# A change to a kernel

A Trainium2 kernel in raw Bass. Each change is traced through the code before it is run; then its result is given, and at the end why.

## The inputs

From the reference program:

~~~python
kernel_name = 'mk_adj_preln_d2_adj_512_28f7ba'
~~~

The reference program's inputs, by name, type and shape:

~~~text
x: float32 [128, 128, 512]
adj: float32 [128, 128]
L0_gnn_b: float32 [128]
L1_gnn_Wq: float32 [512, 512]
L1_gnn_bq: float32 [512]
L1_gnn_Wk: float32 [512, 512]
L1_gnn_bk: float32 [512]
L1_gnn_Wv: float32 [512, 512]
L1_gnn_bv: float32 [512]
~~~

## The kernel

This version passes the check below. Parts that the changes do not touch are left out, as marked.

~~~python
from contextlib import ExitStack
import numpy as np
import concourse.bass as bass
from concourse import mybir
ALU = mybir.AluOpType
ACT = mybir.ActivationFunctionType
F32 = mybir.dt.float32
F16 = mybir.dt.float16
U32 = mybir.dt.uint32
AX = mybir.AxisListType
P = 128
H, HD = 8, 64
GROUP = 4
RING = 8
H_SCALE = 2.0 ** 11
W_SCALE = 2.0 ** 14
P_SCALE = 2.0 ** -21
BIAS_SHARE = 2.0 ** -8
EXP_BITS = 0x7F800000
LOAD_AHEAD, MOMENTS_AHEAD, NORM_AHEAD, PREP_AHEAD, X1_AHEAD = 8, 6, 5, 4, 1
ATTN_BEHIND, OUT_BEHIND = 5, 6
def graph_layers(nc, x, adj, b0, wq, bq, wk, bk, wv, bv, out):
    B, N, D = x.shape
    assert N == P and D == H * HD and B % (2 * GROUP) == 0
    KC = D // P
    VW = HD + 1
    VP = HD + 2
    with ExitStack() as ctx:
# ... lines 29 to 32 left out
        def sem(name):
            return ctx.enter_context(nc.semaphore(name))
        ident = sb("ident", [P, P])
        ones = sb("ones", [P, P])
        adj_sb = sb("adj_sb", [P, P])
        mask8 = sb("mask8", [P, P])
        adjT = sb("adjT", [P, 2, P], F16)
        w_raw = sb("w_raw", [P, 3, KC, D])
        w16 = sb("w16", [P, 3, 2, KC, D], F16)
        bqk = sb("bqk", [P, 2, KC])
        b0_col = sb("b0_col", [P, 1])
        bv_rows = sb("bv_rows", [P, D])
        peak = sb("peak", [P, 4])
        peak_all = sb("peak_all", [P, 4])
        peak_min = sb("peak_min", [P, 4])
        pow2 = sb("pow2", [P, 4])
        pow2_inv = sb("pow2_inv", [P, 4])
        pow2_inv15 = sb("pow2_inv15", [P, 4])
        pow2_invx = sb("pow2_invx", [P, 4])
        up = sb("up", [P, 4])
        down = sb("down", [P, 4])
        undo = sb("undo", [P, 3])
        redo = sb("redo", [P, 2])
        score_scale = sb("score_scale", [P, 1])
        bqk_peak = sb("bqk_peak", [P, 2])
        w_peak = sb("w_peak", [P, 2])
        bqk_up = sb("bqk_up", [P, 2, KC])
# ... lines 60 to 65 left out
        y = sb("y", [P, 2, D])
        stats = sb("stats", [P, 2, 6])
        mean_var = sb("mean_var", [P, 2, 2])
        var_eps = sb("var_eps", [P, 2, 1])
        inv_std = sb("inv_std", [P, 2, 1])
        h_mul = sb("h_mul", [P, 2, 2])
        h_add = sb("h_add", [P, 2, 1])
        h32 = sb("h32", [P, 2, D])
        h16 = sb("h16", [P, 4, 2, D], F16)
        hT = sb("hT", [P, 2, 2, KC, GROUP, P], F16)
        a_max = sb("a_max", [P, RING, 1])
        c_col = sb("c_col", [P, RING, 1])
        qk32 = sb("qk32", [P, 2, GROUP * P])
        qkT = sb("qkT", [P, 2, 2, 2, KC, GROUP, P], F16)
        v16 = sb("v16", [P, 2, 2, GROUP, H, VP], F16)
        masked = sb("masked", [P, H, P])
        row_max = sb("row_max", [P, H])
        shifted = sb("shifted", [P, H, P])
        probs = sb("probs", [P, H, P])
        probsT = sb("probsT", [P, 2, H, P], F16)
        inv_sum = sb("inv_sum", [P, 2, H // 2])
        out_scale = sb("out_scale", [P, 2, H // 2])
        attn = sb("attn", [P, 2, D])
        proj = ps("proj", [P, 4, 512])
        A_BANK, V_BANK = 2, 3
        sc = ps("sc", [P, 2, 512])
        o_ps = ps("o_ps", [P, 2, 512])
# ... lines 93 to 101 stand in the diff
        hT_done = [sem(f"hT_done{i}") for i in range(GROUP)]
        a_ready, a_evac = sem("a_ready"), sem("a_evac")
        qk_ready, qk_evac, qk_head_done, qk_rest_done = sem("qk_ready"), sem("qk_evac"), sem("qk_head_done"), sem("qk_rest_done")
        v_ready, v_head_done, v_evac = sem("v_ready"), sem("v_head_done"), sem("v_evac")
        s_ready, masked_done, max_done, shifted_done, probs_done = (
            sem("s_ready"), sem("masked_done"), sem("max_done"), sem("shifted_done"), sem("probs_done"))
        pt_ready, pt_head_done, pt_evac = sem("pt_ready"), sem("pt_head_done"), sem("pt_evac")
        o_ready, inv_sum_done, out_scale_done, o_evac = sem("o_ready"), sem("inv_sum_done"), sem("out_scale_done"), sem("o_evac")
        c_done, xc_done, x1_done, y_done = sem("c_done"), sem("xc_done"), sem("x1_done"), sem("y_done")
        def wait(eng, s, count):
            if not isinstance(count, int) or count > 0:
                eng.wait_ge(s, count)
        def in_range(base, k):
# ... lines 115 to 127 stand in the diff
            for k in range(RING):
                slot(B - RING, k)
        block = ctx.enter_context(nc.Block())
        @block.sync
        def _(sp):
            def load(base, k):
                if in_range(base, k):
                    wait(sp, x1_done, base + k - RING + 1)
                    sp.dma_start(x_in[:, k % RING, :], x[base + k, :, :]).then_inc(x_loaded[k % RING], 16)
            def store(base, k):
                if in_range(base, k):
                    sp.wait_ge(y_done, base + k + 1)
# ... lines 140 to 153 stand in the diff
                    sp.dma_start_transpose(
                        hT[:, k // GROUP % 2, :, :, k % GROUP, :].rearrange("p s c n -> p (s c) n"),
                        h16[:, k % 4, :, :].rearrange("p s n -> p (s n)")).then_inc(hT_done[k % GROUP], 16)
            def slot(base, k):
                store(base, k - OUT_BEHIND)
                if isinstance(base, int) and in_range(base, k + PREP_AHEAD):
                    sp.wait_ge(h_rest_done, base + k + PREP_AHEAD + 1)
                    wait(sp, v_ready, base + k - k % GROUP)
                transpose(base, k + PREP_AHEAD)
                load(base, k + LOAD_AHEAD)
            for k in range(PREP_AHEAD):
                sp.wait_ge(h_rest_done, k + 1)
                transpose(0, k)
            slots(sp, slot)
            for k in range(-OUT_BEHIND, 0):
                store(B, k)
            for k in range(2):
                sp.wait_ge(y_stored[k], 16 * (B // 2))
        @block.gpsimd
        def _(pool):
            pool.memset(ident[:, :], 0.0).then_inc(ident_step, 1)
            pool.memset(minus_half[:, :], -0.5).then_inc(pool_const, 1)
            pool.memset(eps[:, :], 1e-5).then_inc(pool_const, 1)
            pool.memset(plus_minus[:, 0:1], H_SCALE).then_inc(pool_const, 1)
            pool.memset(plus_minus[:, 1:2], -H_SCALE).then_inc(pool_const, 1)
            pool.wait_ge(ident_step, 1)
            pool.affine_select(out=ident[:, :], in_=ident[:, :], compare_op=ALU.not_equal, fill=1.0, base=0,
                               pattern=[[-1, P]], channel_multiplier=1).then_inc(ident_step, 1)
            pool.wait_ge(pool_const, 4)
            def norm_scales(base, k):
                if in_range(base, k):
                    r = k % 2
                    m = base + k
                    pool.wait_ge(mv_done, m + 1)
                    pool.tensor_tensor(var_eps[:, r, :], mean_var[:, r, 1:2], eps[:, :], ALU.add).then_inc(norm_step, 1)
                    pool.wait_ge(norm_step, 3 * m + 1)
                    pool.tensor_tensor(inv_std[:, r, :], var_eps[:, r, :], minus_half[:, :],
                                       ALU.pow).then_inc(norm_step, 1)
                    pool.wait_ge(norm_step, 3 * m + 2)
                    wait(pool, h_head_done, m - 1)
                    wait(pool, h32_done, m - 1)
                    pool.tensor_tensor(h_mul[:, r, :], inv_std[:, r, :].to_broadcast([P, 2]), plus_minus[:, :],
                                       ALU.mult).then_inc(norm_step, 1)
                    pool.wait_ge(norm_step, 3 * m + 3)
                    pool.tensor_tensor(h_add[:, r, :], mean_var[:, r, 0:1], h_mul[:, r, 1:2],
                                       ALU.mult).then_inc(norm_done, 1)
            def rest(base, k):
                if in_range(base, k):
                    pool.wait_ge(h32_done, base + k + 1)
                    pool.wait_ge(h_head_done, base + k + 1)
                    if in_range(base, k - 4):
                        pool.wait_ge(a_ready, base + k - 3)
                        wait_transposed(pool, base, k - 4)
                    pool.tensor_tensor(h16[:, k % 4, 1, :], h32[:, k % 2, :], h16[:, k % 4, 0, :],
                                       ALU.subtract).then_inc(h_rest_done, 1)
            def finish(base, k):
                if in_range(base, k):
                    m = base + k
                    pool.wait_ge(o_evac, m + 1)
                    pool.wait_ge(x1_done, m + 1)
                    wait(pool, y_stored[k % 2], (m - k % 2) * 8)
                    pool.tensor_tensor(y[:, k % 2, :], attn[:, k % 2, :], x1[:, k % RING, :],
                                       ALU.add).then_inc(y_done, 1)
            def add_c(base, k):
                if in_range(base, k):
                    m = base + k
                    wait(pool, y_done, m - RING + 1)
                    wait(pool, x1_done, m)
                    pool.tensor_tensor(xbv[:, :], x_in[:, k % RING, :], bv_rows[:, :], ALU.add).then_inc(xc_done, 1)
                    pool.wait_ge(xc_done, m + 1)
                    pool.wait_ge(c_done, m + 1)
                    pool.tensor_tensor(x1[:, k % RING, :], xbv[:, :],
                                       c_col[:, k % RING, :].to_broadcast([P, D]), ALU.add).then_inc(x1_done, 1)
            def qk_rest(base, k, u):
                if in_range(base, k):
                    count = 2 * (base + k) + u % 2 + 1
                    pool.wait_ge(qk_evac, count)
# ... lines 231 to 247 stand in the diff
                rest(base, k + NORM_AHEAD)
                qk_rest(base, k, u)
# ... lines 250 to 256 stand in the diff
        def _(act):
            def normalise(base, k):
                if in_range(base, k):
                    m = base + k
                    act.wait_ge(norm_done, m + 1)
                    wait(act, h_rest_done, m - 1)
                    if in_range(base, k - 4):
                        act.wait_ge(a_ready, m - 3)
                        wait_transposed(act, base, k - 4)
                    args = dict(scale=h_mul[:, k % 2, 0:1], bias=h_add[:, k % 2, :])
                    nc.scalar.activation(h32[:, k % 2, :], x_in[:, k % RING, :], ACT.Relu, **args).then_inc(h32_done, 1)
                    nc.scalar.activation(h16[:, k % 4, 0, :], x_in[:, k % RING, :], ACT.Relu, **args).then_inc(h_head_done, 1)
# ... lines 269 to 274 stand in the diff
                    nc.scalar.activation(qk_place(k, u, 0), place, ACT.Identity, scale=P_SCALE, bias=bias).then_inc(qk_head_done, 1)
                    wait(act, qk_rest_done, count - 2)
                    nc.scalar.activation(qk32[:, u % 2, :], place, ACT.Identity, scale=P_SCALE, bias=bias).then_inc(qk_evac, 1)
            def v_head(base, k):
                if in_range(base, k):
                    act.wait_ge(v_ready, base + k + 1)
                    nc.scalar.activation(v16[:, 0, k // GROUP % 2, k % GROUP, :, 0:HD],
                                         proj[:, V_BANK, :].rearrange("p (h d) -> p h d", d=HD),
                                         ACT.Copy, scale=P_SCALE).then_inc(v_head_done, 1)
            def exps(base, k):
                if in_range(base, k):
                    m = base + k
                    act.wait_ge(shifted_done, m + 1)
                    wait(act, pt_ready, m)
                    nc.scalar.activation(probs[:, :, :], shifted[:, :, :], ACT.Exp, scale=HD ** -0.5).then_inc(probs_done, 1)
            def probs_head(base, k, banks=sc):
                if in_range(base, k):
                    m = base + k
# ... lines 293 to 316 stand in the diff
                u = 2 * (k % GROUP)
                v_head(base, k - 1)
                c_of(base, k + X1_AHEAD)
                normalise(base, k + NORM_AHEAD)
                qk_out(base, k, u)
# ... lines 322 to 332 stand in the diff
        def _(dve):
            def stats_of(base, k):
                if in_range(base, k):
                    m = base + k
                    dve.wait_ge(x_loaded[k % RING], 16 * 1 + (m - k % RING) * 2)
                    nc.vector.bn_stats(stats[:, k % 2, :], x_in[:, k % RING, :]).then_inc(bn_done, 1)
            def moments_wait(base, k):
                if in_range(base, k):
                    dve.wait_ge(bn_done, base + k + 1)
                    wait(dve, norm_done, base + k - 1)
            def moments_of(base, k):
                if in_range(base, k):
                    nc.vector.bn_aggr(mean_var[:, k % 2, :], stats[:, k % 2, :]).then_inc(mv_done, 1)
            def adjacency_out(base, k):
                if in_range(base, k):
                    m = base + k
                    dve.wait_ge(a_ready, m + 1)
                    wait(dve, c_done, m - RING + 1)
                    nc.vector.tensor_reduce(a_max[:, k % RING, :], proj[:, A_BANK, :], AX.X, ALU.max).then_inc(a_evac, 1)
            def v_rest(base, k):
                if in_range(base, k):
                    dve.wait_ge(v_head_done, base + k + 1)
                    nc.vector.scalar_tensor_tensor(
                        v16[:, 1, k // GROUP % 2, k % GROUP, :, 0:HD],
                        proj[:, V_BANK, :].rearrange("p (h d) -> p h d", d=HD), P_SCALE,
                        v16[:, 0, k // GROUP % 2, k % GROUP, :, 0:HD], ALU.mult, ALU.subtract).then_inc(v_evac, 1)
            def probs_rest(base, k, banks=sc):
# ... lines 360 to 373 stand in the diff
                    nc.vector.tensor_reduce(row_max[:, :], masked[:, :, :], AX.X, ALU.max).then_inc(max_done, 1)
                    dve.wait_ge(max_done, m + 1)
                    wait(dve, probs_done, m)
                    nc.vector.tensor_tensor(shifted[:, :, :], masked[:, :, :],
                                            row_max[:, :].unsqueeze(2).to_broadcast([P, H, P]), ALU.subtract).then_inc(shifted_done, 1)
            def attention_out(base, k):
                if in_range(base, k):
                    m = base + k
                    dve.wait_ge(o_ready, m + 1)
                    nc.vector.reciprocal(inv_sum[:, :, :], o_view[:, :, :, HD]).then_inc(inv_sum_done, 1)
                    dve.wait_ge(inv_sum_done, m + 1)
                    nc.vector.tensor_scalar(out_scale[:, :, :], inv_sum[:, :, :], undo[:, 2:3], None,
                                            ALU.mult).then_inc(out_scale_done, 1)
                    dve.wait_ge(out_scale_done, m + 1)
                    wait(dve, y_done, m - 1)
                    nc.vector.tensor_tensor(attn[:, k % 2, :].rearrange("p (t h d) -> p t h d", t=2, d=HD),
# ... lines 390 to 454 stand in the diff
                attention_out(base, k - OUT_BEHIND)
                stats_of(base, k + MOMENTS_AHEAD)
                moments_wait(base, k + MOMENTS_AHEAD)
# ... lines 458 to 472 stand in the diff
            def adjacency(base, k):
                if in_range(base, k):
                    pe.wait_ge(h_rest_done, base + k + 1)
                    wait(pe, a_evac, base + k)
                    for i, (s, t) in enumerate(PAIRS):
                        last = nc.tensor.matmul(proj[:, A_BANK, :], adjT[:, s, :], h16[:, k % 4, t, :],
                                                start=(i == 0), stop=(i == 2))
                    last.then_inc(a_ready, 1)
            def qk_chunk(base, k, u):
                if in_range(base, k):
# ... lines 483 to 488 stand in the diff
                        for i, (s, t) in enumerate(PAIRS):
                            last = nc.tensor.matmul(proj[:, u % 2, :], w16[:, j, s, c, col * P:(col + 1) * P],
                                                    hT[:, k // GROUP % 2, t, c, :, :].rearrange("p g n -> p (g n)"),
                                                    start=(c == 0 and i == 0), stop=(c == KC - 1 and i == 2))
# ... lines 493 to 498 stand in the diff
                            last = nc.tensor.matmul(proj[:, V_BANK, :], hT[:, k // GROUP % 2, s, c, k % GROUP, :],
                                                    w16[:, 2, t, c, :], start=(c == 0 and i == 0),
                                                    stop=(c == KC - 1 and i == 2))
                    last.then_inc(v_ready, 1)
            def scores(base, k, banks=sc, in_tail=False):
                if in_range(base, k):
                    m = base + k
                    pe.wait_ge(qk_rest_done, 2 * (m - k % GROUP + GROUP))
                    if not in_tail:
                        wait(pe, pt_evac, m)
                    for c in range(KC):
                        for i, (s, t) in enumerate(PAIRS):
                            for half in range(2):
                                rows = slice(half * HD, half * HD + HD)
                                last = nc.tensor.matmul(banks[:, half, c * P:(c + 1) * P],
                                                        qkT[rows, k // GROUP % 2, s, 0, c, k % GROUP, :],
                                                        qkT[rows, k // GROUP % 2, t, 1, c, k % GROUP, :],
                                                        start=(i == 0), stop=(i == 2))
                    last.then_inc(s_ready, 1)
            def probs_transposed(base, k, banks=sc):
                if in_range(base, k):
                    pe.wait_ge(probs_done, base + k + 1)
                    for i in range(H):
                        last = nc.tensor.transpose(banks[:, i // 4, i % 4 * P:(i % 4 + 1) * P], probs[:, i, :], ident[:, :])
                    last.then_inc(pt_ready, 1)
            def probs_times_v(base, k):
                if in_range(base, k):
                    m = base + k
                    pe.wait_ge(pt_evac, m + 1)
                    pe.wait_ge(v_evac, m + 1)
                    wait(pe, o_evac, m)
                    for h in range(H):
                        for i, (s, t) in enumerate(PAIRS):
                            w = HD if t else VW
                            last = nc.tensor.matmul(o_view[:, h // 4, h % 4, 0:w], probsT[:, s, h % 2 * 4 + h // 2, :],
                                                    v16[:, t, k // GROUP % 2, k % GROUP, h, 0:w],
                                                    start=(i == 0), stop=(i == 2))
                    last.then_inc(o_ready, 1)
            pe.wait_ge(ident_step, 2)
            pe.wait_ge(adj_loaded, 16)
            nc.tensor.transpose(proj[:, A_BANK, 0:P], adj_sb[:, :], ident[:, :]).then_inc(adjT_ready, 1)
# ... lines 540 to 546 stand in the diff
                qk_chunk(base, k, u)
                qk_chunk(base, k, u + 1)
                probs_transposed(base, k - ATTN_BEHIND)
                adjacency(base, k + PREP_AHEAD)
                v_rows(base, k)
                probs_times_v(base, k - ATTN_BEHIND)
# ... lines 553 to 564 stand in the diff
    import concourse.bacc as _bacc
    from concourse.bass_utils import run_bass_kernel_spmd as _run
    nc = _bacc.Bacc("TRN2", target_bir_lowering=False, num_devices=1)
    arrays, args = {}, []
    for name in _INS:
        a = np.ascontiguousarray(inputs[name])
        arrays[f"in_{name}"] = a
        args.append(nc.dram_tensor(f"in_{name}", a.shape, mybir.dt.from_np(a.dtype), kind="ExternalInput").ap())
    out = nc.dram_tensor("out_x", inputs["x"].shape, F32, kind="ExternalOutput").ap()
    graph_layers(nc, *args, out)
    r = _run(nc, [arrays], core_ids=[0])
    return r.results[0]["out_x"]
~~~

## The check

Each version is built for the chip and then run in the instruction-level simulator with its race detector on. The run must end, and the outputs must be finite and agree with the reference within bounds. A version can fail by a data race, a semaphore race, a deadlock, NaN or inf, wrong values, a read of memory that it has not written, or a refusal by the build. The simulator fills memory that was never written with NaN and refuses most reads of bytes that still belong to an earlier tile.

## Change 1, to the kernel above

~~~diff
--- before.py
+++ after.py
@@ -93,9 +93,12 @@
         o_view = o_ps[:, :, 0:H // 2 * VW].rearrange("p t (h e) -> p t h e", e=VW)
         x_loaded = [sem(f"x_loaded{i}") for i in range(RING)]
         y_stored = [sem(f"y_stored{i}") for i in range(2)]
-        adj_loaded, w_loaded, bias_loaded = sem("adj_loaded"), sem("w_loaded"), sem("bias_loaded")
+        adj_loaded, bias_loaded = sem("adj_loaded"), sem("bias_loaded")
+        w_loaded = [sem(f"w_loaded{j}") for j in range(3)]
         ident_step, pool_const = sem("ident_step"), sem("pool_const")
         peak_done, peak_all_done, scale_step, scale_done = sem("peak_done"), sem("peak_all_done"), sem("scale_step"), sem("scale_done")
+        w_peak_done, down_done, undo_done, redo_done, bias_done, score_scale_done = (
+            sem("w_peak_done"), sem("down_done"), sem("undo_done"), sem("redo_done"), sem("bias_done"), sem("score_scale_done"))
         mask_done, adjT_ready, heads_done, rests_done = sem("mask_done"), sem("adjT_ready"), sem("heads_done"), sem("rests_done")
         bn_done, mv_done, norm_step, norm_done = sem("bn_done"), sem("mv_done"), sem("norm_step"), sem("norm_done")
         h32_done, h_head_done, h_rest_done = sem("h32_done"), sem("h_head_done"), sem("h_rest_done")
@@ -115,13 +118,16 @@
             return not isinstance(base, int) or 0 <= base + k < B
         def qk_place(k, u, part):
             return qkT[:, k // GROUP % 2, part, u // KC, u % KC, :, :].rearrange("p g n -> p (g n)")
+        MATRICES = (3, 0, 2, 1)
         TAIL = [(B, k) for k in range(-ATTN_BEHIND, 0)]
-        pairs_of_banks = (sc, proj)
+        pairs_of_banks = (sc, proj[:, 0:2, :], proj[:, 2:4, :])
         def wait_transposed(eng, base, k):
             eng.wait_ge(hT_done[k % GROUP], 4 * (base + k - k % GROUP) + 16)
-        def slots(eng, slot):
+        def slots(eng, slot, after_first=None):
             for k in range(RING):
                 slot(0, k)
+                if k == 0 and after_first:
+                    after_first()
             with eng.Fori(RING, B - 2 * RING + 1, RING) as base:
                 for k in range(RING):
                     slot(base, k)
@@ -140,14 +146,11 @@
                     sp.dma_start(out[base + k, :, :], y[:, k % 2, :]).then_inc(y_stored[k % 2], 16)
             load(0, 0)
             sp.dma_start(adj_sb[:, :], adj).then_inc(adj_loaded, 16)
-            load(0, 1)
-            for j, w in enumerate((wq, wk, wv)):
-                sp.dma_start(w_raw[:, j, :, :], w.rearrange("(c p) n -> p c n", p=P)).then_inc(w_loaded, 16)
-            sp.dma_start(b0_col[:, :], b0.rearrange("(p a) -> p a", a=1)).then_inc(bias_loaded, 16)
-            sp.dma_start(bqk[:, 0, :], bq.rearrange("(c p) -> p c", p=P), allow_slow_non_contiguous=True).then_inc(bias_loaded, 16)
-            sp.dma_start(bqk[:, 1, :], bk.rearrange("(c p) -> p c", p=P), allow_slow_non_contiguous=True).then_inc(bias_loaded, 16)
-            sp.dma_start(bv_rows[:, :], bv.partition_broadcast(P)).then_inc(bias_loaded, 16)
-            for k in range(2, LOAD_AHEAD):
+            for k in range(1, PREP_AHEAD):
+                load(0, k)
+            for j, w in ((0, wq), (2, wv), (1, wk)):
+                sp.dma_start(w_raw[:, j, :, :], w.rearrange("(c p) n -> p c n", p=P)).then_inc(w_loaded[j], 16)
+            for k in range(PREP_AHEAD, LOAD_AHEAD):
                 load(0, k)
             def transpose(base, k):
                 if in_range(base, k):
@@ -231,17 +234,26 @@
                     pool.wait_ge(qk_head_done, count)
                     pool.tensor_tensor(qk_place(k, u, 1), qk32[:, u % 2, :], qk_place(k, u, 0),
                                        ALU.subtract).then_inc(qk_rest_done, 1)
+            def peak_over_rows(i):
+                c = MATRICES[i]
+                pool.wait_ge(peak_done, i + 1)
+                pool.partition_all_reduce(peak_all[:, c:c + 1], peak[:, c:c + 1], P,
+                                          bass.bass_isa.ReduceOp.max).then_inc(peak_all_done, 1)
             norm_scales(0, 0)
-            pool.wait_ge(peak_done, 6)
-            pool.partition_all_reduce(peak_all[:, :], peak[:, :], P, bass.bass_isa.ReduceOp.max).then_inc(peak_all_done, 1)
-            for k in range(MOMENTS_AHEAD):
-                if k:
-                    norm_scales(0, k)
-                if k < NORM_AHEAD:
-                    rest(0, k)
+            peak_over_rows(0)
+            rest(0, 0)
+            for k in range(1, PREP_AHEAD):
+                norm_scales(0, k)
+                rest(0, k)
+            peak_over_rows(1)
+            norm_scales(0, 4)
+            peak_over_rows(2)
+            rest(0, 4)
+            norm_scales(0, 5)
             pool.wait_ge(bias_loaded, 64)
             for k in range(X1_AHEAD):
                 add_c(0, k)
+            assert (NORM_AHEAD, MOMENTS_AHEAD) == (5, 6)
             def slot(base, k):
                 u = 2 * (k % GROUP)
                 add_c(base, k + X1_AHEAD)
@@ -250,7 +262,7 @@
                 finish(base, k - OUT_BEHIND)
                 norm_scales(base, k + MOMENTS_AHEAD)
                 qk_rest(base, k, u + 1)
-            slots(pool, slot)
+            slots(pool, slot, after_first=lambda: peak_over_rows(3))
             for k in range(-OUT_BEHIND, 0):
                 finish(B, k)
         @block.scalar
@@ -269,6 +281,8 @@
             def qk_out(base, k, u):
                 if in_range(base, k):
                     count = 2 * (base + k) + u % 2 + 1
+                    if isinstance(base, int) and base == 0 and k % GROUP % 2 == 0 and k < GROUP:
+                        act.wait_ge(bias_done, u // KC + 1)
                     act.wait_ge(qk_ready, count)
                     place = proj[:, u % 2, :]
                     bias = bqk_up[:, u // KC, u % KC:u % KC + 1]
@@ -293,24 +307,33 @@
                     act.wait_ge(pt_ready, m + 1)
                     wait(act, o_ready, m)
                     nc.scalar.activation(probsT[:, 0, :, :].rearrange("p h n -> p (h n)"),
-                                         banks[:, 0:2, :].rearrange("p t n -> p (t n)"), ACT.Copy).then_inc(pt_head_done, 1)
+                                         banks[:, :, :].rearrange("p t n -> p (t n)"), ACT.Copy).then_inc(pt_head_done, 1)
             def c_of(base, k):
                 if in_range(base, k):
                     m = base + k
+                    if isinstance(base, int) and m == 0:
+                        act.wait_ge(down_done, 1)
                     act.wait_ge(a_evac, m + 1)
                     wait(act, x1_done, m - RING + 1)
                     nc.scalar.activation(c_col[:, k % RING, :], a_max[:, k % RING, :], ACT.Relu, scale=down[:, 3:4],
                                          bias=b0_col[:, :]).then_inc(c_done, 1)
+            def w_head(j, batch):
+                act.wait_ge(scale_done, batch + 1)
+                nc.scalar.activation(w16[:, j, 0, :, :], w_raw[:, j, :, :], ACT.Identity, scale=up[:, j:j + 1]).then_inc(heads_done, 1)
+            act.dma_start(b0_col[:, :], b0.rearrange("(p a) -> p a", a=1)).then_inc(bias_loaded, 16)
+            act.dma_start(bqk[:, 0, :], bq.rearrange("(c p) -> p c", p=P), allow_slow_non_contiguous=True).then_inc(bias_loaded, 16)
+            act.dma_start(bqk[:, 1, :], bk.rearrange("(c p) -> p c", p=P), allow_slow_non_contiguous=True).then_inc(bias_loaded, 16)
+            act.dma_start(bv_rows[:, :], bv.partition_broadcast(P)).then_inc(bias_loaded, 16)
             normalise(0, 0)
-            act.wait_ge(scale_done, 2)
+            act.wait_ge(scale_done, 1)
             act.wait_ge(adjT_ready, 1)
             nc.scalar.activation(adjT[:, 0, :], proj[:, A_BANK, 0:P], ACT.Identity, scale=up[:, 3:4]).then_inc(heads_done, 1)
-            for j in range(3):
-                nc.scalar.activation(w16[:, j, 0, :, :], w_raw[:, j, :, :], ACT.Identity, scale=up[:, j:j + 1]).then_inc(heads_done, 1)
-            for k in range(1, NORM_AHEAD):
+            for k in range(1, PREP_AHEAD):
                 normalise(0, k)
+            w_head(0, 1)
+            normalise(0, 4)
+            w_head(2, 2)
             act.wait_ge(bias_loaded, 64)
-            act.wait_ge(scale_done, 6)
             for k in range(X1_AHEAD):
                 c_of(0, k)
             def slot(base, k):
@@ -322,11 +345,11 @@
                 exps(base, k - ATTN_BEHIND)
                 qk_out(base, k, u + 1)
                 probs_head(base, k - ATTN_BEHIND)
-            slots(act, slot)
+            slots(act, slot, after_first=lambda: w_head(1, 3))
             v_head(B, -1)
             exps(*TAIL[0])
             for i, graph in enumerate(TAIL):
-                probs_head(*graph, pairs_of_banks[i % 2])
+                probs_head(*graph, pairs_of_banks[i % 3])
                 if i + 1 < len(TAIL):
                     exps(*TAIL[i + 1])
         @block.vector
@@ -360,14 +383,14 @@
                 if in_range(base, k):
                     dve.wait_ge(pt_head_done, base + k + 1)
                     nc.vector.tensor_tensor(probsT[:, 1, :, :].rearrange("p h n -> p (h n)"),
-                                            banks[:, 0:2, :].rearrange("p t n -> p (t n)"),
+                                            banks[:, :, :].rearrange("p t n -> p (t n)"),
                                             probsT[:, 0, :, :].rearrange("p h n -> p (h n)"), ALU.subtract).then_inc(pt_evac, 1)
             def softmax_shift(base, k, banks=sc):
                 if in_range(base, k):
                     m = base + k
                     wait(dve, shifted_done, m)
                     dve.wait_ge(s_ready, m + 1)
-                    nc.vector.scalar_tensor_tensor(masked[:, :, :], banks[:, 0:2, :].rearrange("p t (h n) -> p (t h) n", n=P),
+                    nc.vector.scalar_tensor_tensor(masked[:, :, :], banks[:, :, :].rearrange("p t (h n) -> p (t h) n", n=P),
                                                    score_scale[:, :], mask8[:, :].unsqueeze(1).to_broadcast([P, H, P]),
                                                    ALU.mult, ALU.add).then_inc(masked_done, 1)
                     dve.wait_ge(masked_done, m + 1)
@@ -390,65 +413,90 @@
                                             o_view[:, :, :, 0:HD],
                                             out_scale[:, :, :].unsqueeze(3).to_broadcast([P, 2, H // 2, HD]),
                                             ALU.mult).then_inc(o_evac, 1)
-            stats_of(0, 0)
-            moments_wait(0, 0)
-            moments_of(0, 0)
-            dve.wait_ge(adj_loaded, 16)
-            nc.vector.tensor_reduce(peak[:, 3:4], adj_sb[:, :], AX.X, ALU.max, apply_absolute_value=True).then_inc(peak_done, 1)
-            nc.vector.tensor_scalar(mask8[:, :], adj_sb[:, :], 0.0, -8e9, ALU.is_equal, ALU.mult).then_inc(mask_done, 1)
-            nc.vector.memset(v16[:, 0, :, :, :, HD:VW].rearrange("p a g h e -> p (a g h) e"), 1.0).then_inc(mask_done, 1)
-            dve.wait_ge(w_loaded, 48)
-            for j in range(3):
-                nc.vector.tensor_reduce(w_peak[:, j:j + 1] if j < 2 else peak[:, 2:3],
-                                        w_raw[:, j, :, :].rearrange("p c n -> p (c n)"), AX.X, ALU.max,
-                                        apply_absolute_value=True).then_inc(peak_done, 1)
-            dve.wait_ge(bias_loaded, 64)
-            nc.vector.tensor_reduce(bqk_peak[:, :], bqk[:, :, :], AX.X, ALU.max, apply_absolute_value=True).then_inc(peak_done, 1)
-            dve.wait_ge(peak_done, 5)
-            nc.vector.scalar_tensor_tensor(peak[:, 0:2], bqk_peak[:, :], BIAS_SHARE, w_peak[:, :], ALU.mult, ALU.max).then_inc(peak_done, 1)
-            dve.wait_ge(peak_all_done, 1)
-            nc.vector.tensor_scalar(peak_min[:, :], peak_all[:, :], 2.0 ** -40, None, ALU.max).then_inc(scale_step, 1)
-            dve.wait_ge(scale_step, 1)
-            nc.vector.tensor_scalar(pow2[:, :].bitcast(U32), peak_min[:, :].bitcast(U32), EXP_BITS, None,
-                                    ALU.bitwise_and).then_inc(scale_step, 1)
-            dve.wait_ge(scale_step, 2)
-            nc.vector.reciprocal(pow2_inv[:, :], pow2[:, :]).then_inc(scale_step, 1)
-            dve.wait_ge(scale_step, 3)
-            nc.vector.tensor_scalar(pow2_inv15[:, :], pow2_inv[:, :], 1.5, None, ALU.mult).then_inc(scale_step, 1)
-            dve.wait_ge(scale_step, 4)
-            nc.vector.tensor_scalar(pow2_invx[:, :].bitcast(U32), pow2_inv15[:, :].bitcast(U32), EXP_BITS, None,
-                                    ALU.bitwise_and).then_inc(scale_step, 1)
-            dve.wait_ge(scale_step, 5)
-            nc.vector.tensor_scalar(up[:, :], pow2_invx[:, :], W_SCALE, None, ALU.mult).then_inc(scale_done, 1)
-            nc.vector.tensor_scalar(down[:, :], pow2[:, :], 1.0 / (W_SCALE * H_SCALE), None, ALU.mult).then_inc(scale_done, 1)
-            dve.wait_ge(scale_done, 2)
-            nc.vector.tensor_scalar(undo[:, :], down[:, 0:3], 1.0 / P_SCALE, None, ALU.mult).then_inc(scale_done, 1)
-            nc.vector.tensor_scalar(redo[:, :], up[:, 0:2], H_SCALE * P_SCALE, None, ALU.mult).then_inc(scale_done, 1)
-            dve.wait_ge(scale_done, 4)
-            nc.vector.tensor_tensor(score_scale[:, :], undo[:, 0:1], undo[:, 1:2], ALU.mult).then_inc(scale_done, 1)
-            nc.vector.tensor_tensor(bqk_up[:, :, :], bqk[:, :, :], redo[:, :].unsqueeze(2).to_broadcast([P, 2, KC]),
-                                    ALU.mult).then_inc(scale_done, 1)
-            dve.wait_ge(heads_done, 1)
-            nc.vector.scalar_tensor_tensor(adjT[:, 1, :], proj[:, A_BANK, 0:P], up[:, 3:4], adjT[:, 0, :],
-                                           ALU.mult, ALU.subtract).then_inc(rests_done, 1)
-            for k in range(1, GROUP):
+            def moments(k):
                 stats_of(0, k)
                 moments_wait(0, k)
                 moments_of(0, k)
-            for j in range(3):
-                dve.wait_ge(heads_done, j + 2)
+            def w_peak_of(j, i):
+                dve.wait_ge(w_loaded[j], 16)
+                flat = w_raw[:, j, :, :].rearrange("p c n -> p (c n)")
+                if j == 2:
+                    nc.vector.tensor_reduce(peak[:, 2:3], flat, AX.X, ALU.max, apply_absolute_value=True).then_inc(peak_done, 1)
+                    return
+                nc.vector.tensor_reduce(w_peak[:, j:j + 1], flat, AX.X, ALU.max, apply_absolute_value=True).then_inc(w_peak_done, 1)
+                dve.wait_ge(w_peak_done, 2 + j)
+                nc.vector.scalar_tensor_tensor(peak[:, j:j + 1], bqk_peak[:, j:j + 1], BIAS_SHARE, w_peak[:, j:j + 1],
+                                               ALU.mult, ALU.max).then_inc(peak_done, 1)
+            def scales_of(i):
+                c = slice(MATRICES[i], MATRICES[i] + 1)
+                dve.wait_ge(peak_all_done, i + 1)
+                nc.vector.tensor_scalar(peak_min[:, c], peak_all[:, c], 2.0 ** -40, None, ALU.max).then_inc(scale_step, 1)
+                dve.wait_ge(scale_step, 5 * i + 1)
+                nc.vector.tensor_scalar(pow2[:, c].bitcast(U32), peak_min[:, c].bitcast(U32), EXP_BITS, None,
+                                        ALU.bitwise_and).then_inc(scale_step, 1)
+                dve.wait_ge(scale_step, 5 * i + 2)
+                nc.vector.reciprocal(pow2_inv[:, c], pow2[:, c]).then_inc(scale_step, 1)
+                dve.wait_ge(scale_step, 5 * i + 3)
+                nc.vector.tensor_scalar(pow2_inv15[:, c], pow2_inv[:, c], 1.5, None, ALU.mult).then_inc(scale_step, 1)
+                dve.wait_ge(scale_step, 5 * i + 4)
+                nc.vector.tensor_scalar(pow2_invx[:, c].bitcast(U32), pow2_inv15[:, c].bitcast(U32), EXP_BITS, None,
+                                        ALU.bitwise_and).then_inc(scale_step, 1)
+                dve.wait_ge(scale_step, 5 * i + 5)
+                nc.vector.tensor_scalar(down[:, c], pow2[:, c], 1.0 / (W_SCALE * H_SCALE), None, ALU.mult).then_inc(down_done, 1)
+                nc.vector.tensor_scalar(up[:, c], pow2_invx[:, c], W_SCALE, None, ALU.mult).then_inc(scale_done, 1)
+            def projection_scales(j, i):
+                dve.wait_ge(down_done, i + 1)
+                nc.vector.tensor_scalar(undo[:, j:j + 1], down[:, j:j + 1], 1.0 / P_SCALE, None, ALU.mult).then_inc(undo_done, 1)
+                if j < 2:
+                    dve.wait_ge(scale_done, i + 1)
+                    nc.vector.tensor_scalar(redo[:, j:j + 1], up[:, j:j + 1], H_SCALE * P_SCALE, None, ALU.mult).then_inc(redo_done, 1)
+                    dve.wait_ge(redo_done, j + 1)
+                    nc.vector.tensor_scalar(bqk_up[:, j, :], bqk[:, j, :], redo[:, j:j + 1], None, ALU.mult).then_inc(bias_done, 1)
+            def w_rest(j, i):
+                dve.wait_ge(heads_done, i + 1)
                 nc.vector.scalar_tensor_tensor(w16[:, j, 1, :, :].rearrange("p c n -> p (c n)"),
                                                w_raw[:, j, :, :].rearrange("p c n -> p (c n)"), up[:, j:j + 1],
                                                w16[:, j, 0, :, :].rearrange("p c n -> p (c n)"),
                                                ALU.mult, ALU.subtract).then_inc(rests_done, 1)
-            for k in range(GROUP, MOMENTS_AHEAD):
-                stats_of(0, k)
-                moments_wait(0, k)
-                moments_of(0, k)
-            for k in range(PREP_AHEAD):
-                adjacency_out(0, k)
+            moments(0)
+            dve.wait_ge(adj_loaded, 16)
+            nc.vector.tensor_reduce(peak[:, 3:4], adj_sb[:, :], AX.X, ALU.max, apply_absolute_value=True).then_inc(peak_done, 1)
+            moments(1)
+            scales_of(0)
+            moments(2)
+            dve.wait_ge(scale_done, 1)
+            dve.wait_ge(heads_done, 1)
+            nc.vector.scalar_tensor_tensor(adjT[:, 1, :], proj[:, A_BANK, 0:P], up[:, 3:4], adjT[:, 0, :],
+                                           ALU.mult, ALU.subtract).then_inc(rests_done, 1)
+            nc.vector.tensor_scalar(mask8[:, :], adj_sb[:, :], 0.0, -8e9, ALU.is_equal, ALU.mult).then_inc(mask_done, 1)
+            nc.vector.memset(v16[:, 0, :, :, :, HD:VW].rearrange("p a g h e -> p (a g h) e"), 1.0).then_inc(mask_done, 1)
+            moments(3)
+            dve.wait_ge(bias_loaded, 64)
+            nc.vector.tensor_reduce(bqk_peak[:, :], bqk[:, :, :], AX.X, ALU.max, apply_absolute_value=True).then_inc(w_peak_done, 1)
+            w_peak_of(0, 1)
+            adjacency_out(0, 0)
+            adjacency_out(0, 1)
+            scales_of(1)
+            w_peak_of(2, 2)
+            w_rest(0, 1)
+            projection_scales(0, 1)
+            moments(4)
+            adjacency_out(0, 2)
+            scales_of(2)
+            adjacency_out(0, 3)
+            w_rest(2, 2)
+            projection_scales(2, 2)
+            moments(5)
             dve.wait_ge(mask_done, 2)
-            dve.wait_ge(scale_done, 6)
+            dve.wait_ge(undo_done, 2)
+            def k_scales():
+                w_peak_of(1, 3)
+                scales_of(3)
+                projection_scales(1, 3)
+                w_rest(1, 3)
+                dve.wait_ge(undo_done, 3)
+                nc.vector.tensor_tensor(score_scale[:, :], undo[:, 0:1], undo[:, 1:2], ALU.mult).then_inc(score_scale_done, 1)
+                dve.wait_ge(score_scale_done, 1)
             def slot(base, k):
                 softmax_shift(base, k - ATTN_BEHIND)
                 v_rest(base, k - 1)
@@ -458,15 +506,17 @@
                 adjacency_out(base, k + PREP_AHEAD)
                 moments_of(base, k + MOMENTS_AHEAD)
                 probs_rest(base, k - ATTN_BEHIND)
-            slots(dve, slot)
+            slots(dve, slot, after_first=k_scales)
             v_rest(B, -1)
+            softmax_shift(*TAIL[0], pairs_of_banks[0])
             attention_out(B, -OUT_BEHIND)
-            softmax_shift(*TAIL[0], pairs_of_banks[0])
             for i, graph in enumerate(TAIL):
                 if i + 1 < len(TAIL):
-                    softmax_shift(*TAIL[i + 1], pairs_of_banks[(i + 1) % 2])
-                probs_rest(*graph, pairs_of_banks[i % 2])
-                attention_out(*graph)
+                    softmax_shift(*TAIL[i + 1], pairs_of_banks[(i + 1) % 3])
+                probs_rest(*graph, pairs_of_banks[i % 3])
+                if i:
+                    attention_out(*TAIL[i - 1])
+            attention_out(*TAIL[-1])
         @block.tensor
         def _(pe):
             PAIRS = ((0, 0), (0, 1), (1, 0))
@@ -483,6 +533,8 @@
                     if u == 0:
                         for i in range(GROUP):
                             wait_transposed(pe, base, k + i)
+                    if isinstance(base, int) and base == 0 and k < GROUP:
+                        pe.wait_ge(rests_done, 2 if u < KC else 4)
                     wait(pe, qk_evac, 2 * (base + k) - 1 + u % 2)
                     j, col = u // KC, u % KC
                     for c in range(KC):
@@ -493,6 +545,8 @@
                     last.then_inc(qk_ready, 1)
             def v_rows(base, k):
                 if in_range(base, k):
+                    if isinstance(base, int) and base + k == 0:
+                        pe.wait_ge(rests_done, 3)
                     wait(pe, v_evac, base + k)
                     for c in range(KC):
                         for i, (s, t) in enumerate(PAIRS):
@@ -540,7 +594,6 @@
             pe.wait_ge(rests_done, 1)
             for k in range(PREP_AHEAD):
                 adjacency(0, k)
-            pe.wait_ge(rests_done, 4)
             def slot(base, k):
                 u = 2 * (k % GROUP)
                 scores(base, k - ATTN_BEHIND)
@@ -553,12 +606,16 @@
             slots(pe, slot)
             scores(*TAIL[0])
             pe.wait_ge(qk_evac, 2 * B)
+            scores(*TAIL[1], pairs_of_banks[1], in_tail=True)
             for i, (base, k) in enumerate(TAIL):
-                if i + 1 < len(TAIL):
-                    if i:
+                probs_transposed(base, k, pairs_of_banks[i % 3])
+                if i + 2 < len(TAIL):
+                    if i == 0:
+                        pe.wait_ge(a_evac, B)
+                        pe.wait_ge(v_evac, B)
+                    else:
                         pe.wait_ge(pt_evac, base + k)
-                    scores(*TAIL[i + 1], pairs_of_banks[(i + 1) % 2], in_tail=True)
-                probs_transposed(base, k, pairs_of_banks[i % 2])
+                    scores(*TAIL[i + 2], pairs_of_banks[(i + 2) % 3], in_tail=True)
                 probs_times_v(base, k)
 _INS = ["x", "adj", "L0_gnn_b", "L1_gnn_Wq", "L1_gnn_bq", "L1_gnn_Wk", "L1_gnn_bk", "L1_gnn_Wv", "L1_gnn_bv"]
 def kernel(**inputs):
~~~

### Trace

1. The hunks in order.
 - `w_loaded` splits in three; new semaphores `w_peak_done`, `down_done`, `undo_done`, `redo_done`, `bias_done`, `score_scale_done`.
 - `MATRICES`; three pairs of banks (`sc`, `proj` 0-1, `proj` 2-3); an `after_first` hook in `slots`.
 - SP: loads 1-3, then weights q, v, k, then loads 4-7. The bias DMAs move to the Scalar queue.
 - Pool: all-reduces of one column, spread out; the prologue is reordered.
 - Scalar: `bias_done`, `down_done`, `w_head`; `w_head(1, 3)` after slot 0; tail banks `i % 3`.
 - Vector: scales per column, new prologue, `k_scales` after slot 0, `attention_out` later in the tail.
 - PE: `rests_done` waits of 2, 3, 4 at the users; scores run two graphs ahead in the tail.

2. Does each count name the right producer? `peak_done` counts adj 1, q 2, v 3, k 4, which is `MATRICES = (3, 0, 2, 1)` with `peak_done, i + 1`. `scale_step` takes five per batch, matching `5 * i + n`. `scale_done` and `down_done` rise one per batch. `w_peak_done`: bias 1, q 2, k 3; the waits `2 + j` are 2 and 3. `heads_done`: adjT 1, q 2, v 3, k 4; `w_rest` waits `i + 1` = 2, 3, 4. All increments of each are on one engine, so the numbers agree.

3. Do same-engine reads on Vector have waits? The Trainium skill, on VectorE, says the DRAIN does not make a same-engine read-after-write safe. `bqk_peak` is covered by `w_peak_done` 2; `pow2` to `down` by `scale_step` 5i+5; `undo` by `down_done, i + 1`; `redo` by `scale_done, i + 1`; `bqk_up` by `redo_done, j + 1`, with q 1 and k 2. `w_rest` reads `up`: `heads_done` i+1 follows Scalar's `scale_done, batch + 1`. The adjT remainder has `scale_done` 1 directly. `score_scale` reads two `undo` columns after `undo_done` 3, and is itself awaited by `score_scale_done` 1. `attention_out` reads `undo[:, 2:3]`, written second, behind `undo_done` 2.

4. Do the other engines see their new inputs? `c_of` with m = 0 waits `down_done` 1, batch 0 being column 3, and `b0_col` still has `bias_loaded` 64. `qk_out` at k=0 has u=0,1 and waits `bias_done` 1; at k=2 u=4,5 wait 2; k=1 and k=3 follow on the same queue. PE waits `rests_done` 2 for u below 4, which is w16 q; 4 for u 4-7, which includes k; v_rows at graph 0 waits 3, q then v. The four bias DMAs share a semaphore, but every wait is for the full 64, as the skill page on DMA asks. `w_loaded[j]` serves one DMA with a wait of 16. `mask8` and the ones of `v16` keep `mask_done` 2.

5. Can the prologue stop? Vector: moments 0, adj peak, moments 1 (no `norm_done` needed), `scales_of(0)`. Pool gives `peak_all_done` 1 before `rest(0, 0)`. Scalar does normalise 0, then adjT after `scale_done` 1. Vector moments 2 needs `norm_done` 1 and moments 3 needs 2; Pool gives the second after `rest(0, 0)`, which needs only normalise 0. Scalar then does graphs 1-3, Pool follows. Vector's `adjacency_out` 0 and 1 need PE and `h_rest_done` 1, 2. `scales_of(1)` needs Pool past `rest(0, 3)`: normalise 3 needs `norm_done` 4 and `h_rest_done` 2. No link goes back to Vector beyond moments 3.

6. Next stretch. `w_rest(0, 1)` needs `w_head(0, 1)`, which comes after normalise 3 and `scale_done` 2. Moments 4 needs `norm_done` 3. Pool's norm_scales 4 needs `mv_done` 5, then takes all-reduce 2 with `peak_done` 3 already issued by `w_peak_of(2, 2)`. Scalar normalise 4 needs `norm_done` 5 and `a_ready` 1; `w_head(2, 2)` needs `scale_done` 3, given after `adjacency_out` 2. `rest(0, 4)` needs transpose 0 from SP, which waits only `h_rest_done` 1. Moments 5 needs `norm_done` 4. The order closes.

7. Slot 0 and the hooks. Pool's slot 0 ends with `qk_rest` counts 1, 2, fed by Scalar after PE's q chunks; norm_scales 6 needs Vector's moments 6, in Vector's slot 0. Vector's `adjacency_out(0, 4)` needs `h_rest_done` 5 and PE's chunks, both available. Then Vector raises `peak_done` 4, Pool all-reduces, Vector scales, Scalar converts, Vector raises `rests_done` 4. PE first asks for 4 in slot 2. Does slot 1 of any engine precede these and block? Each hook precedes slot 1 on its engine, and none waits on another's slot 1.

8. The tail has T0 = B-5 to T4 = B-1, with pairs sc, 0-1, 2-3, sc, 0-1. T1 scores follow `qk_evac` 2B, and `qk_rest_done` 2B also covers Scalar's head read. T2 writes banks 2-3 after `a_evac` B and `v_evac` B; the latter follows `v_head`. T3 reuses sc after `pt_evac` B-4, which is T0 evacuated; T4 reuses banks 0-1 after B-3, T1 evacuated. Each transpose over its own scores waits `probs_done`, which follows Vector's read through shifted and masked. The skill page on PSUM demands ordering by bank; these waits give it, and the two halves still use separate banks.

9. Can the tail stop? Vector runs softmax T0, then attention B-6, whose `o_ready` B-5 came from PE's last slot. PE at i=0 transposes T0, scores T2, then multiplies with `o_evac` B-5. Vector i=0: softmax T1 needs Scalar's exp T0, then probs_rest T0. i=1: softmax T2, probs_rest T1, attention T0; PE's product T1 needs `o_evac` B-4, raised there, while probs_rest T1 needs only the transpose T1 and `o_ready` B-4 before it. At i=4 probs_rest T4 needs PE's product T3, which needs attention T2 from i=3; then attention T3 frees product T4, and the final attention T4 follows. No cycle appears.

10. Are shapes and legality sound? Each `MATRICES` slice keeps `[P, 1]`; `banks[:, :, :]` is two banks on every pair, 1024 columns for `probsT`'s eight by 128. Pool touches SBUF only. The bias DMAs are plain copies on Scalar, so only SP carries transposes. No buffer grows. The Trainium skill does not say anything of `partition_all_reduce` on one column.

11. Weighing: no fault was found. The riskiest new access is T2's scores in banks 2-3, closed by `pe.wait_ge(a_evac, B)` and `pe.wait_ge(v_evac, B)`. The forecast is a pass, the single-column all-reduce being a small residual doubt.

Verdict before the run: it passes the check (chance of passing: 88 in 100).

### Result

The version passed the check.

## Why change 1 passed

A near version deadlocked:

~~~text
DeadlockException: Deadlock detected!
simulate(): machine quiescent with 19 timeline(s) still parked — deadlock:
  core 0 I-1260: parked on SemWait { wait: SyncWait { sync_type: semaphore, id: 120, ant_name: Some("scale_done"), wait_mode: sem_ge_imm, wait_value: Some(3), wait_reg: None }, receive_overhead_ns: 8 }
  core 0 I-2029: parked on SemWait { wait: SyncWait { sync_type: semaphore, id: 118, ant_name: Some("peak_all_done"), wait_mode: sem_ge_imm, wait_value: Some(3), wait_reg: None }, receive_overhead_ns: 7 }
[cut]
~~~

From that version to this one:

~~~diff
--- before.py
+++ after.py
@@ -248,7 +248,7 @@
             peak_over_rows(1)
             norm_scales(0, 4)
-            norm_scales(0, 5)
             peak_over_rows(2)
             rest(0, 4)
+            norm_scales(0, 5)
             pool.wait_ge(bias_loaded, 64)
             for k in range(X1_AHEAD):
~~~

The easiest place to break is the Pool prologue, where `norm_scales(0, 5)` stands among the all-reduces. It begins with `pool.wait_ge(mv_done, m + 1)`, so it needs `mv_done` 6, and only Vector's `moments(5)` gives that. Vector issues `moments(5)` after `scales_of(2)`, which waits `dve.wait_ge(peak_all_done, i + 1)`, that is 3. Pool raises that third count in `peak_over_rows(2)`.

The deciding rule is from the code: each queue runs in order, so Pool must issue `peak_over_rows(2)` before it waits for `moments(5)`. This version does so, with `norm_scales(0, 5)` after `rest(0, 4)`.

The near version put `norm_scales(0, 5)` before `peak_over_rows(2)`, which makes a cycle of Pool and Vector. The message agrees: I-2029 is parked on `peak_all_done` 3, the wait in `scales_of(2)`, and I-1260 on `scale_done` 3, which is `w_head(2, 2)` on Scalar, starved by it. Pool's own wait is in the cut part; it is likely `mv_done` 6. `rest(0, 4)` may stay ahead because it needs `normalise(0, 4)`, which Scalar issues before `w_head(2, 2)`.

A run on the chip is not run.

The trace in hindsight. Step 6 decided it: it puts all-reduce 2 before `moments(5)` with the right counts (`peak_done` 3, `scale_done` 3, `norm_done` 4). It never follows `norm_scales(0, 5)`, whose `mv_done` 6 is the link that broke the near version.

Step 5 is false in "No link goes back to Vector beyond moments 3": `peak_over_rows(1)` waits `peak_done` 2, raised by `w_peak_of(0, 1)` after `moments(3)`. It is harmless, since that precedes `scales_of(1)` on Vector.

The result settles, in the simulator, the doubt about the one-column `partition_all_reduce`, and the tail bank reuse of steps 8 and 9.

To carry over. When a prologue is reordered across in-order queues, list for each wait the producer's place in its own queue, and check that nothing the waiting queue issues later is needed before that producer, for every call including the last.
